# A change to a kernel

A Trainium2 kernel in raw Bass for eight cores. Each change is traced through the code before it is run; then its result is given, and at the end why.

## The inputs

From the reference program:

~~~python
kernel_name = 'mk_seq_preln_d1_jaxref_2048_480d27'
~~~

The reference program's inputs, by name, type and shape, before any split over the cores:

~~~text
L0_attn_u: float32 [1, 8192, 2048]
L0_attn_A_factors: float32 [8, 2, 2]
L0_attn_W_b_rank: float32 [2048, 64]
L0_attn_W_b_state: float32 [64, 256]
L0_attn_W_c_rank: float32 [256, 64]
L0_attn_W_c_model: float32 [64, 2048]
L0_attn_D_vec: float32 [2048]
L0_ffn_gate_w: int32 [8192, 2048]
L0_ffn_gate_scale: float32 [8192]
L0_ffn_up_w: int32 [8192, 2048]
L0_ffn_up_scale: float32 [8192]
L0_ffn_down_w: int32 [2048, 8192]
L0_ffn_down_scale: float32 [2048]
~~~

## The kernel

This version passes the check below. Parts that the changes do not touch are left out, as marked.

~~~python
import numpy as np
import concourse.bass as bass
import concourse.mybir as mybir
from concourse.bass_utils import run_bass_kernel_spmd
from contextlib import ExitStack
F32 = mybir.dt.float32
BF16 = mybir.dt.bfloat16
F16 = mybir.dt.float16
U8 = mybir.dt.uint8
AF = mybir.ActivationFunctionType
ALU = mybir.AluOpType
NCORE = 8
T = 1024
H = 512
KC = 16
D = 2048
NG = 4
NP = 8
UG = 3 * NP
NU = NG * UG
WB = NP * 128
NX = 8
NR = 3
NW = 3
EPS = 1e-5
LAG = 7
def build_nc():
    nc = bass.Bass("TRN2", target_bir_lowering=False)
    u_in = nc.dram_tensor("u_in", [D, T], F32, kind="ExternalInput")
    w_d = nc.dram_tensor("w_d", [NU, 128, 4 * WB], U8, kind="ExternalInput")
    wbr_d = nc.dram_tensor("wbr_d", [128, KC * 64], F32, kind="ExternalInput")
    wcmt_d = nc.dram_tensor("wcmt_d", [128, KC * 64], F32, kind="ExternalInput")
    wbs_d = nc.dram_tensor("wbs_d", [64, 256], F32, kind="ExternalInput")
    wcr_d = nc.dram_tensor("wcr_d", [128, 128], F32, kind="ExternalInput")
    wcm_d = nc.dram_tensor("wcm_d", [64, D], F32, kind="ExternalInput")
    dv_d = nc.dram_tensor("dv_d", [128, KC], F32, kind="ExternalInput")
    dvr_d = nc.dram_tensor("dvr_d", [1, D], F32, kind="ExternalInput")
    af_d = nc.dram_tensor("af_d", [1, 32], F32, kind="ExternalInput")
    gsc_d = nc.dram_tensor("gsc_d", [128, 64], F32, kind="ExternalInput")
    usc_d = nc.dram_tensor("usc_d", [128, 64], F32, kind="ExternalInput")
    dsc_d = nc.dram_tensor("dsc_d", [128, KC], F32, kind="ExternalInput")
    out_d = nc.dram_tensor("out_d", [D, T], F32, kind="ExternalOutput")
    ctx = ExitStack()
    sb = lambda name, shape, dt: ctx.enter_context(nc.sbuf_tensor(name, shape, dt))
    sem = lambda name: ctx.enter_context(nc.semaphore(name))
    with nc.sbuf_tensor("xln", [128, KC * T], BF16) as xln:
# ... lines 47 to 49 left out
    sbe = lambda name, shape, dt: early.enter_context(nc.sbuf_tensor(name, shape, dt))
    with nc.sbuf_tensor("xu", [128, 3 * T], F16) as xu:
        pass
    xsq = sbe("xsq", [128, 4 * T], BF16)
    t3c = sbe("t3c", [128, D], BF16)
    rows = sbe("rows", [35, T], F32)
    cf = sbe("cf", [128, 2 * T], F16)
    early.close()
# ... lines 58 to 63 left out
    p1_sb = sbe("p1_sb", [64, T], BF16)
    g2_sb = sbe("g2_sb", [128, T], BF16)
    e_sb = sbe("e_sb", [128, T], BF16)
    early.close()
    w2 = sb("w2", [128, 7 * WB], F16)
    w_sb = (w0, w1, w2)
    with nc.sbuf_tensor("x_sb", [128, KC * T], F32) as x_sb:
# ... lines 71 to 74 left out
    with nc.sbuf_tensor("wt_sb", [128, 8 * 64], BF16) as wt_sb:
# ... lines 76 to 78 left out
    q2_sb = sbe("q2_sb", [64, 256], F32)
    qt_sb = sbe("qt_sb", [128, 128], F32)
    wcr_sb = sbe("wcr_sb", [128, 128], F32)
    onesf = sbe("onesf", [128, 128], F32)
    ident = sbe("ident", [128, 128], F32)
    identb = sbe("identb", [128, 128], BF16)
    identh = sbe("identh", [128, 128], F16)
    wbr_f = sbe("wbr_f", [128, KC * 64], F32)
    wcm_f = sbe("wcm_f", [128, KC * 64], F32)
    wsum = sbe("wsum", [128, 64], F32)
    r2b = sbe("r2b", [128, T], BF16)
    early.close()
    ts0 = sb("ts0", [128, 4 * H], F32)
# ... lines 92 to 97 left out
    af_sb = sb("af_sb", [64, 32], F32)
    g_sb = sb("g_sb", [64, 128], BF16)
    m_sb = sb("m_sb", [64, 64], BF16)
    sel = sb("sel", [128, 2], BF16)
    wc = sb("wc", [128, KC * 4], BF16)
    dv_sb = sb("dv_sb", [128, KC], F32)
# ... lines 104 to 107 left out
    sm = sb("sm", [128, 12 * 8], F32)
    rcol = sb("rcol", [128, 3 * 8], BF16)
    t3x = sb("t3x", [128, T], BF16)
    t3w = sb("t3w", [65, D], BF16)
    zx = sb("zx", [65, T], BF16)
    r1b = sb("r1b", [128, T], BF16)
    xs = sb("xs", [128, T], F32)
    eps_sb = sb("eps_sb", [128, 1], F32)
    n128 = sb("n128", [128, 1], F32)
    bank = [ctx.enter_context(nc.psum_tensor(f"bank{i}", [128, T], F32)) for i in range(4)]
    PA, PQ, PX, PS = bank
    Y = (PX, PS)
    PB = ((bank[0][:, 0:H], bank[0][:, H:T], bank[1][:, 0:H], bank[1][:, H:T]),
# ... lines 121 to 134 left out
    zero_set = sem("zero_set")
    wt_zero = sem("wt_zero")
    bfly = sem("bfly")
    wbr_sum = sem("wbr_sum")
# ... lines 139 to 146 left out
    wdv_mm = sem("wdv_mm")
    wdv_cent = sem("wdv_cent")
    dvc_done = sem("dvc_done")
    dsum_done = sem("dsum_done")
    dsum_mm = sem("dsum_mm")
    ndm_done = sem("ndm_done")
    t3c_mm = sem("t3c_mm")
    t3c_cp = sem("t3c_cp")
    m_mm = sem("m_mm")
    m_cp = sem("m_cp")
    qt_mm = sem("qt_mm")
    qt_cp = sem("qt_cp")
    gw_mm = sem("gw_mm")
    gw_cp = sem("gw_cp")
    x_cast = sem("x_cast")
    x_sq = sem("x_sq")
# ... lines 163 to 165 left out
    p1s_cp = [sem("p1s_cp0"), sem("p1s_cp1")]
    rowa_cp = sem("rowa_cp")
    rowc_cp = sem("rowc_cp")
    g_mm = sem("g_mm")
    g2_cp = [sem("g2_cp0"), sem("g2_cp1")]
    zx_cp = sem("zx_cp")
    mg_mm = sem("mg_mm")
    e_done = sem("e_done")
    st_mm = sem("st_mm")
    es_mm = sem("es_mm")
    stat = sem("stat")
    var1 = sem("var1")
    ln_done = sem("ln_done")
    r_done = sem("r_done")
    var2 = sem("var2")
    rc_done = sem("rc_done")
    wt_done = sem("wt_done")
    r1_mm = sem("r1_mm")
    r1_cp = sem("r1_cp")
    r2_mm = sem("r2_mm")
    r2_cp = sem("r2_cp")
    sa_mm = sem("sa_mm")
    sx_mm = sem("sx_mm")
# ... lines 189 to 233 left out
    def xk(k, lo=0, hi=T):
        return x_sb[:, k * T + lo:k * T + hi]
    def tile8(a):
        return a.rearrange("p (t c) -> p t c", t=8)
    def sm8(i):
        return sm[:, i * 8:(i + 1) * 8]
    def res_chunk(n):
        gr, what, j = unit(n)
        ci = NP * gr + j - 1
        return ci if what == 0 and 0 <= ci < KC else None
    def xlnk(k, lo=0, hi=T):
        return xln[:, k * T + lo:k * T + hi]
    def xhk(k):
        return xh[:, k * T:(k + 1) * T]
    def half(hh):
        return hh * H, (hh + 1) * H
    def unit(n):
        gr, i = divmod(n + 2, UG)
        if i < 2 * NP:
            return gr, i % 2, i // 2
        return gr, 2, i - 2 * NP
    def c11_count(n):
        gr, what, j = unit(n)
        return 2 * NP * gr + (NP if what == 2 else 0) + j
    def pair_tiles(gr, j):
        return 2 * NP * gr + j, 2 * NP * gr + NP + j
    A11, A12, A22, S3, S1, S2, S4 = range(7)
    def wblk(n, b):
        return w_sb[(n + 2) % NW][:, b * WB:(b + 1) * WB]
    def wk(n, b, k):
        return w_sb[(n + 2) % NW][:, b * WB + k * 128:b * WB + (k + 1) * 128]
    B11, T3, B21, B22, T1, T2, T4 = range(7)
    def hk(b, j):
        return hb[:, (b * NP + j) * H:(b * NP + j + 1) * H]
    def xk16(b, k):
        if b < T1:
            o = ((b // 2) * NP + k) * T + (b % 2) * H
            return xh[:, o:o + H]
        o = ((b - T1) * NP + k) * H
        return xt[:, o:o + H]
    def xall(b):
        if b < T1:
            v = xh[:, (b // 2) * NP * T:(b // 2 + 1) * NP * T]
            v = v.rearrange("p (k s) -> p k s", s=T)
            return v[:, :, (b % 2) * H:(b % 2 + 1) * H]
        v = xt[:, (b - T1) * NP * H:(b - T1 + 1) * NP * H]
        return v.rearrange("p (k s) -> p k s", s=H)
    C11, U2, P1, U3 = range(4)
    def ts(n, i):
        return ts_sb[n % 2][:, i * H:(i + 1) * H]
    def sg(i):
        return sg_sb[:, i * H:(i + 1) * H]
    with nc.Block() as blk:
        @blk.sync
        def _(y):
            y.dma_start(wbr_f[:, :], wbr_d[:, :]).then_inc(wbr_in, 16)
            per = KC // NX
            for q in range(NX):
                y.dma_start(x_v[:, per * q:per * (q + 1), :],
                            u_v[:, per * q:per * (q + 1), :]).then_inc(x_in[q], 16)
                if q == 0:
                    y.dma_start(wcm_f[:, :], wcmt_d[:, :]).then_inc(wcm_in, 16)
            for u in range(NR):
                y.dma_start(raw_sb[u][:, :], w_d[u, :, :]).then_inc(raw_in[u], 16)
            for c in range(KC):
                y.wait_ge(x_in[c * NX // KC], 16)
                y.dma_start(out_v[:, c, :], xk(c)).then_inc(x1_st, 16)
# ... lines 301 to 327 left out
        def _(g):
            g.memset(t3c[64:128, :], 0.0).then_inc(zero_set, 1)
            g.wait_ge(zero_set, 1)
            g.memset(t3c[96:97, :], 1.0).then_inc(zero_set, 1)
            g.memset(rows[:, :], 0.0).then_inc(zero_set, 1)
            g.dma_start(gs_sb[:, :], gsc_d[:, :]).then_inc(scl_in, 16)
            g.dma_start(us_sb[:, :], usc_d[:, :]).then_inc(scl_in, 16)
            g.dma_start(ds_sb[:, :], dsc_d[:, :]).then_inc(scl_in, 16)
            g.wait_ge(ones_set, 1)
            g.wait_ge(zero_set, 3)
            g.affine_select(ident[:, :], onesf[:, :], pattern=[[1, 128]], base=0,
                            channel_multiplier=-1, compare_op=ALU.is_equal,
                            fill=0.0).then_inc(ident_set, 1)
            g.dma_start(t3c[64:65, :], dvr_d[:, :]).then_inc(t3c_in, 16)
            qs = (q0_sb, q1_sb)
            def butterfly(lvl):
                a, b = 1 << lvl, 128 >> lvl
                def v4(q):
                    return q[:, :].rearrange("p (a i b) -> p a i b", a=a, i=2, b=b)
                def fac(i):
                    col = lvl * 4 + 2 * i
                    f = af_sb[:, col:col + 2].unsqueeze(1).unsqueeze(3)
                    return f.to_broadcast([64, a, 2, b])
                src, dst, tmp = v4(qs[lvl % 2]), v4(qs[(lvl + 1) % 2]), v4(q2_sb)
                if lvl > 0:
                    g.wait_ge(bfly, 3 * lvl)
                g.tensor_mul(dst, src[:, :, 0:1, :].to_broadcast([64, a, 2, b]), fac(0)).then_inc(bfly, 1)
                g.tensor_mul(tmp, src[:, :, 1:2, :].to_broadcast([64, a, 2, b]), fac(1)).then_inc(bfly, 1)
                g.wait_ge(bfly, 3 * lvl + 2)
                g.tensor_add(dst, dst, tmp).then_inc(bfly, 1)
            g.wait_ge(af_in, 32)
            for lvl in range(8):
                butterfly(lvl)
            g.dma_start(t3w[0:64, :], wcm_d[:, :]).then_inc(t3w_in, 16)
            g.dma_start(t3w[64:65, :], dvr_d[:, :]).then_inc(t3w_in, 16)
            g.wait_ge(qt_mm, 1)
            g.memset(wt_sb[:, :], 0.0).then_inc(wt_zero, 1)
            g.wait_ge(raw_in[0], 16)
            for b in range(4):
                g.tensor_scalar_add(wblk(-2, b), raw_sb[0][:, b * WB:(b + 1) * WB],
                                    -128.0).then_inc(conv0[0], 1)
            g.wait_ge(x1_st, 16 * KC)
            for n in range(NU - 3):
                gr, what, c = unit(n)
                ci = res_chunk(n)
                if ci is not None:
# ... lines 374 to 392 left out
        def _(t):
            t.wait_ge(ones_set, 1)
            t.wait_ge(wbr_sum, 1)
            t.matmul(PS[:, 0:64], onesf[:, :], wsum[:, :], start=True, stop=True).then_inc(wbr_mm, 1)
            def wcm_mean():
                t.wait_ge(wcm_sum, 1)
                t.matmul(PS[:, H:H + 64], onesf[:, :], wsum[:, :],
                         start=True, stop=True).then_inc(wcm_mm, 1)
            def wdv_mean():
                t.wait_ge(dsum_done, 2)
                t.matmul(PS[:, 64:66], onesf[:, :], dsum[:, :],
                         start=True, stop=True).then_inc(dsum_mm, 1)
                t.wait_ge(wdv_sum, 1)
                t.matmul(PS[:, H + 64:H + 128], onesf[:, :], wsum[:, :],
                         start=True, stop=True).then_inc(wdv_mm, 1)
            def t3c_tiles(half_of):
                t.wait_ge(idents_cp, 2)
                t.wait_ge(wq1_done, 1)
                t.wait_ge(ndm_done, 1)
                t.wait_ge(wdv_cent, 1)
                if half_of > 0:
                    t.wait_ge(t3c_cp, half_of)
                for i in range(8):
                    k = 8 * half_of + i
                    mm = t.matmul(PS[0:64, i * 128:(i + 1) * 128], wb[:, k * 128 + 64:(k + 1) * 128],
                                  identb[:, :], start=True, stop=True)
                mm.then_inc(t3c_mm, 1)
            def gram():
                t.wait_ge(t3c_cp, 2)
                for k in range(KC):
                    w = wb[:, k * 128 + 64:(k + 1) * 128]
                    mm = t.matmul(PS[0:64, 0:64], w, w, start=(k == 0), stop=(k == KC - 1))
                mm.then_inc(m_mm, 1)
            def state_t():
                t.wait_ge(ident_set, 1)
                t.wait_ge(bfly, 24)
                t.matmul(PS[:, H:H + 64], q0_sb[:, 0:128], ident[0:64, 0:64],
                         start=True, stop=True)
                t.matmul(PS[:, H + 64:H + 128], q0_sb[:, 128:256], ident[0:64, 0:64],
                         start=True, stop=True).then_inc(qt_mm, 1)
            def state_g():
                t.wait_ge(att_in, 16)
                t.wait_ge(qt_cp, 1)
                t.matmul(PS[0:64, H:H + 64], qt_sb[:, 0:64], wcr_sb[:, 0:64],
                         start=True, stop=False)
                t.matmul(PS[0:64, H:H + 64], qt_sb[:, 64:128], wcr_sb[:, 64:128],
                         start=False, stop=True).then_inc(gw_mm, 1)
            def pass_b(k):
                for hh in range(2):
                    lo, hi = half(hh)
                    mm = t.matmul(PQ[:, lo:hi], wb[:, k * 128:(k + 1) * 128], xlnk(k, lo, hi),
                                  start=(k == 0), stop=(k == KC - 1))
                mm.then_inc(b_mm, 1)
            for k in range(KC):
                st, sp = (k == 0), (k == KC - 1)
                sq = (k % 4) * T
                t.wait_ge(x_cast, k + 1)
                if k == 0:
                    t.wait_ge(wbr_cent, 1)
                    t.wait_ge(dvc_done, 4)
                if k == LAG:
                    t.wait_ge(wdv_cent, 1)
                for hh in range(2):
                    lo, hi = half(hh)
                    mm = t.matmul(PA[:, lo:hi], wa[:, k * 128:(k + 1) * 128], xlnk(k, lo, hi),
                                  start=st, stop=sp)
                mm.then_inc(a_mm, 1)
                t.wait_ge(x_sq, k + 1)
                for hh in range(2):
                    lo, hi = half(hh)
                    mm = t.matmul(PX[0:3, lo:hi], wc[:, k * 4:k * 4 + 3], xsq[:, sq + lo:sq + hi],
                                  start=st, stop=sp)
                mm.then_inc(c_mm, 1)
                if k == 1:
                    wcm_mean()
                if k == 5:
                    wdv_mean()
                if k == 7:
                    t3c_tiles(0)
                if k == 9:
                    t3c_tiles(1)
                if k == 11:
                    gram()
                if k == 12:
                    state_t()
                if k == 14:
                    state_g()
                if k >= LAG:
                    pass_b(k - LAG)
            for k in range(KC - LAG, KC - 5):
                pass_b(k)
            t.wait_ge(gw_cp, 2)
            t.wait_ge(m_cp, 1)
            for hh in range(2):
                lo, hi = half(hh)
                t.wait_ge(p1s_cp[hh], 1)
                t.matmul(PS[:, lo:hi], g_sb[:, :], p1_sb[:, lo:hi],
                         start=True, stop=True).then_inc(g_mm, 1)
            for k in range(KC - 5, KC):
                pass_b(k)
            for hh in range(2):
                lo, hi = half(hh)
                t.wait_ge(g2_cp[hh], 1)
                t.matmul(PQ[0:64, lo:hi], m_sb[:, :], g2_sb[0:64, lo:hi], start=False, stop=True,
                         skip_group_check=True).then_inc(mg_mm, 1)
            t.wait_ge(rowa_cp, 1)
            t.wait_ge(rowc_cp, 1)
            for i in range(8):
                mm = t.matmul(PA[:, i * 35:(i + 1) * 35], rows[:, i * 128:(i + 1) * 128],
                              ident[0:35, 0:35], start=True, stop=True)
            mm.then_inc(st_mm, 1)
            t.wait_ge(e_done, 2)
            for i in range(8):
                mm = t.matmul(PA[:, H + i * 2:H + i * 2 + 2], e_sb[:, i * 128:(i + 1) * 128],
                              sel[:, :], start=True, stop=True)
            mm.then_inc(es_mm, 1)
            def spread(ps, of, mm_sem):
                for i in range(8):
                    mm = t.matmul(ps[:, i * 128:(i + 1) * 128], of(i), identb[:, :],
                                  start=True, stop=True)
                    if i == 3:
                        mm.then_inc(mm_sem, 1)
                mm.then_inc(mm_sem, 1)
            def idle_work(n):
                for i in range(n):
                    t.matmul(PA[:, 0:H], identb[:, :], xlnk(i, 0, H), start=True, stop=True)
            t.wait_ge(rc_done, 1)
            spread(PQ, lambda i: rcol[:, i:i + 1].to_broadcast([128, 128]), r1_mm)
            idle_work(6)
            t.wait_ge(rc_done, 2)
            spread(PX, lambda i: rcol[:, 8 + i:9 + i].to_broadcast([128, 128]), r2_mm)
            t.wait_ge(wt_done, 1)
            spread(PS[0:64, :], lambda i: rcol[:, 16 + i:17 + i].to_broadcast([128, 64]), sa_mm)
            t.wait_ge(wt_done, 3)
            spread(PS[64:128, :], lambda i: wt_sb[:, i * 64:(i + 1) * 64], sx_mm)
            idle_work(12)
            t.wait_ge(t3c_in, 16)
            def ymm(k):
                t.wait_ge(xu_done, k + 1)
                if k == 0:
                    t.wait_ge(t3x_done, 3)
                    t.wait_ge(r2_cp, 2)
                if k >= 2:
                    t.wait_ge(xln_done, k - 1)
                for hh in range(2):
                    lo, hi = half(hh)
                    t.matmul(Y[k % 2][:, lo:hi], t3c[0:97, k * 128:(k + 1) * 128], t3x[0:97, lo:hi],
                             start=True, stop=False)
                    mm = t.matmul(Y[k % 2][:, lo:hi], identh[:, :],
                                  xu[:, (k % 3) * T + lo:(k % 3) * T + hi], start=False, stop=True)
                mm.then_inc(y_mm, 1)
            def std(k, u):
                for i in range(4):
                    lo, hi = half(i % 2)
                    b = (A11, A12, S3, A22)[2 * (i // 2) + k // NP]
                    mm = t.matmul(PB[u][i], wk(u - 2, b, k % NP), xh[:, k * T + lo:k * T + hi],
                                  start=(k == 0), stop=(k == KC - 1))
                    if k == KC - 1:
                        mm.then_inc((std_gate, std_up)[u], 1)
                return mm
            for k in range(KC + 1):
                if k < KC:
                    ymm(k)
                if k >= 1:
                    t.wait_ge(xln_done, k)
                    if k == 1:
                        t.wait_ge(conv0[0], 4)
                        t.wait_ge(r1_cp, 2)
                    std(k - 1, 0)
            t.wait_ge(conv0[1], 4)
            for k in range(KC):
                mm = std(k, 1)
                if k == NP - 1:
                    mm.then_inc(std_half, 1)
            for n in range(NU - 2):
                gr, what, j = unit(n)
                BA, BB, BC, BD = PB[n % 2]
# ... lines 570 to 617 left out
                for k in range(NP):
                    mm = t.matmul(BA, wk(n, A12, k), mv(B21, k), start=False, stop=(k == NP - 1),
                                  skip_group_check=True)
                mm.then_inc(p2_mm, 1)
                ci = res_chunk(n)
                if ci is not None:
# ... lines 624 to 628 left out
                    for hh in range(2):
                        lo, hi = half(hh)
                        t.matmul(PB[(n + 1 + hh) % 2][1], t3w[:, ci * 128:(ci + 1) * 128],
                                 zx[:, lo:hi], start=True, stop=True).then_inc(res_mm, 1)
                t.wait_ge(u3_done, n + 1)
                if fresh:
# ... lines 635 to 637 left out
                for k in range(NP):
                    mm = t.matmul(BD, wk(n, A22, k), mv(T4, k), start=False, stop=(k == NP - 1),
                                  skip_group_check=True)
                mm.then_inc(p4_mm, 1)
                t.wait_ge(c22_done, n + 1)
                t.wait_ge(s_done, 4 * n + 4)
                for k in range(NP):
                    mm = t.matmul(BC, wk(n, S4, k), mv(B22, k), start=False, stop=(k == NP - 1),
                                  skip_group_check=True)
                mm.then_inc(p3_mm, 1)
        @blk.scalar
        def _(s):
            s.dma_start(dv_sb[:, :], dv_d[:, :]).then_inc(dv_in, 16)
            s.dma_start(af_sb[:, :], af_d[0:1, :].to_broadcast([64, 32])).then_inc(af_in, 16)
            s.dma_start(q0_sb[:, :], wbs_d[:, :]).then_inc(af_in, 16)
            s.dma_start(wcr_sb[:, :], wcr_d[:, :]).then_inc(att_in, 16)
            s.wait_ge(ones_set, 3)
            for k in range(KC):
                s.wait_ge(x_in[k * NX // KC], 16)
                if k >= 4:
                    s.wait_ge(c_mm, k - 3)
                s.activation(xsq[:, (k % 4) * T:(k % 4 + 1) * T], xk(k),
                             AF.Square).then_inc(x_sq, 1)
                if k in (9, 11):
                    i = (k - 9) // 2
                    s.wait_ge(t3c_mm, i + 1)
                    s.copy(t3c[0:64, i * T:(i + 1) * T], PS[0:64, :]).then_inc(t3c_cp, 1)
            def convert0(b):
                s.wait_ge(raw_in[1], 16)
                s.activation(wblk(-1, b), raw_sb[1][:, b * WB:(b + 1) * WB], AF.Identity,
                             bias=n128[:, :]).then_inc(conv0[1], 1)
            def rstd(i, var_sem):
                s.wait_ge(var_sem, 1)
                s.activation(sm8(8 + i), sm8(3 if i == 0 else 7), AF.Ln,
                             bias=eps_sb[:, :]).then_inc(ln_done, 1)
                s.wait_ge(ln_done, i + 1)
                s.activation(sm8(10 + i), sm8(8 + i), AF.Exp, scale=-0.5).then_inc(r_done, 1)
            s.wait_ge(a_mm, KC)
            s.copy(p1_sb[:, 0:H], PA[0:64, 0:H]).then_inc(p1s_cp[0], 1)
            s.wait_ge(p1s_cp[1], 1)
            s.copy(rows[0:3, :], PA[64:67, :]).then_inc(rowa_cp, 1)
            s.wait_ge(g_mm, 1)
            s.copy(g2_sb[:, 0:H], PS[:, 0:H]).then_inc(g2_cp[0], 1)
            rstd(0, var1)
            for hh in range(2):
                lo, hi = half(hh)
                s.wait_ge(r1_mm, hh + 1)
                s.copy(r1b[:, lo:hi], PQ[:, lo:hi]).then_inc(r1_cp, 1)
            rstd(1, var2)
            s.wait_ge(r2_mm, 1)
            s.copy(r2b[:, 0:H], PX[:, 0:H]).then_inc(r2_cp, 1)
            s.wait_ge(sx_mm, 2)
            s.copy(t3x[64:128, :], PS[64:128, :]).then_inc(t3x_done, 1)
            for k in range(KC):
                s.wait_ge(y_mm, k + 1)
                s.copy(xhk(k), Y[k % 2][:, :]).then_inc(xln_done, 1)
                if k == 1:
                    s.copy(zx[0:64, :], g2_sb[0:64, :]).then_inc(zx_cp, 1)
                if k == 4:
                    s.activation(zx[64:65, :], rows[0:1, :], AF.Identity, scale=-1.0).then_inc(zx_cp, 1)
                if k % 4 == 3:
                    convert0(k // 4)
            s.wait_ge(scl_in, 48)
            s.wait_ge(x1_st, 16 * KC)
            def convert(n, b):
                if b == 0:
                    s.wait_ge(raw_in[(n + 2) % NR], 16 * ((n + 2) // NR + 1))
                    if n >= NW:
                        s.wait_ge(p3_mm, n - NW + 1)
                    elif n == 1:
                        s.wait_ge(std_gate, 4)
                    elif n == 2:
                        s.wait_ge(std_up, 4)
                s.activation(w_sb[(n + 2) % NW][:, b * WB:(b + 2) * WB],
                             raw_sb[(n + 2) % NR][:, b * WB:(b + 2) * WB], AF.Identity,
                             bias=n128[:, :]).then_inc(conv, 1)
# ... lines 714 to 722 left out
            for n in range(NU - 2):
                gr, what, j = unit(n)
                BA = PB[n % 2][0]
                s.wait_ge(p1_mm, n + 1)
                if n >= 2:
# ... lines 728 to 731 left out
                    if pwhat == 2:
                        s.wait_ge(out_st[n % 2], 32 * (4 * pgr + pj // 2 + 1))
                s.copy(ts(n, P1), BA).then_inc(p1_cp, 1)
                if n + 2 < NU - 2:
                    convert(n + 2, 0)
# ... lines 737 to 758 left out
        def _(v):
            v.memset(onesf[:, :], 1.0).then_inc(ones_set, 1)
            v.memset(eps_sb[:, :], EPS)
            v.memset(n128[:, :], -128.0)
            v.memset(sel[:, :], 0.0)
            wa_v = wa[:, :].rearrange("p (k r) -> p k r", r=128)
            wb_v = wb[:, :].rearrange("p (k r) -> p k r", r=128)
# ... lines 766 to 769 left out
            v.drain()
            v.memset(sel[0:64, 0:1], 2.0 / D)
            v.memset(sel[64:128, 1:2], 1.0 / D)
            v.memset(wa_v[:, :, 64:65], 1.0 / D)
            v.memset(wc_v[:, :, 0:1], 1.0 / D)
            v.drain().then_inc(ones_set, 2)
            def stack_sum(src, sem_of):
                v.tensor_reduce(wsum[:, :], src[:, :].rearrange("p (k r) -> p r k", r=64),
                                axis=mybir.AxisListType.X, op=ALU.add).then_inc(sem_of, 1)
            def centre(dst, src, lo, sem_of):
                v.scalar_tensor_tensor(dst, PS[:, lo:lo + 64].unsqueeze(1).to_broadcast([128, KC, 64]),
                                       -1.0 / D, src, ALU.mult, ALU.add).then_inc(sem_of, 1)
            def cast(k):
                v.wait_ge(x_in[k * NX // KC], 16)
                v.tensor_copy(xlnk(k), xk(k)).then_inc(x_cast, 1)
# ... lines 785 to 795 left out
                                op=ALU.add).then_inc(dsum_done, 1)
            v.wait_ge(wbr_mm, 1)
            centre(wa_v[:, :, 0:64], wbr_v, 0, wbr_cent)
            v.wait_ge(ident_set, 1)
            v.tensor_copy(identb[:, :], ident[:, :]).then_inc(idents_cp, 1)
            v.tensor_copy(identh[:, :], ident[:, :]).then_inc(idents_cp, 1)
            cast(0)
            cast(1)
            v.wait_ge(wcm_in, 16)
            stack_sum(wcm_f, wcm_sum)
            cast(2)
            v.wait_ge(wcm_mm, 1)
            centre(wcm_v, wcm_v, H, wcm_cent)
            cast(3)
            v.wait_ge(wcm_cent, 1)
            v.tensor_copy(wb_v[:, :, 64:128], wcm_v).then_inc(wq1_done, 1)
            v.wait_ge(wq1_done, 1)
            v.tensor_mul(wcm_v, wcm_v,
                         dv_sb[:, :].unsqueeze(2).to_broadcast([128, KC, 64])).then_inc(wdv_done, 1)
            cast(4)
            v.wait_ge(wdv_done, 1)
            stack_sum(wcm_f, wdv_sum)
            cast(5)
            v.wait_ge(dsum_mm, 1)
            v.tensor_scalar_mul(ndm[:, :], PS[:, 64:66], -1.0).then_inc(ndm_done, 1)
            v.wait_ge(wdv_mm, 1)
            centre(wb_v[:, :, 0:64], wcm_v, H + 64, wdv_cent)
            for k in range(6, KC):
                cast(k)
                if k == 13:
                    v.wait_ge(m_mm, 1)
                    v.tensor_scalar_mul(m_sb[:, :], PS[0:64, 0:64], 0.5).then_inc(m_cp, 1)
                if k == 14:
                    v.wait_ge(qt_mm, 1)
                    v.tensor_copy(qt_sb[:, :], PS[:, H:H + 128]).then_inc(qt_cp, 1)
            v.wait_ge(gw_mm, 1)
            for i in range(2):
                v.tensor_copy(g_sb[:, i * 64:(i + 1) * 64], PS[0:64, H:H + 64]).then_inc(gw_cp, 1)
            v.wait_ge(a_mm, KC)
            v.tensor_copy(p1_sb[:, H:T], PA[0:64, H:T]).then_inc(p1s_cp[1], 1)
            v.wait_ge(c_mm, KC)
            v.tensor_copy(rows[32:35, :], PX[0:3, :]).then_inc(rowc_cp, 1)
            v.wait_ge(g_mm, 2)
            v.tensor_copy(g2_sb[:, H:T], PS[:, H:T]).then_inc(g2_cp[1], 1)
            for hh in range(2):
                lo, hi = half(hh)
                v.wait_ge(g2_cp[hh], 1)
                v.wait_ge(mg_mm, hh + 1)
                v.tensor_mul(e_sb[:, lo:hi], PQ[:, lo:hi], g2_sb[:, lo:hi]).then_inc(e_done, 1)
            m0, e1, e2, s0, f1, f2 = [tile8(st6[:, :])[:, :, i] for i in (0, 1, 2, 32, 33, 34)]
            tok = PA[:, H:H + 16].rearrange("p (t c) -> p t c", t=8)
            gyy, gxy = tok[:, :, 0], tok[:, :, 1]
            zm, v1, vv, r1, r2 = sm8(1), sm8(3), sm8(7), sm8(10), sm8(11)
            a0, a1, a2, a3 = sm8(0), sm8(4), sm8(5), sm8(6)
            mu, mr = sm8(2), sm8(6)
            def after(i):
                v.wait_ge(stat, i)
            v.wait_ge(st_mm, 1)
            v.tensor_copy(st6[:, :], PA[:, 0:280]).then_inc(stat, 1)
            after(1)
            v.tensor_mul(a0, m0, m0).then_inc(stat, 1)
# ... lines 857 to 869 left out
            after(7)
            v.tensor_mul(a2, a2, m0).then_inc(stat, 1)
            after(9)
            v.tensor_sub(a1, f1, a1).then_inc(stat, 1)
            after(10)
            v.tensor_sub(a2, f2, a2).then_inc(stat, 1)
            v.wait_ge(es_mm, 1)
            after(11)
            v.tensor_add(a1, gxy, a1).then_inc(stat, 1)
            after(12)
            v.tensor_sub(a2, a2, a3).then_inc(stat, 1)
            v.wait_ge(r_done, 1)
            v.tensor_copy(rcol[:, 0:8], r1).then_inc(rc_done, 1)
            after(14)
            v.tensor_add(a2, gyy, a2).then_inc(stat, 1)
            v.tensor_mul(mu, zm, r1).then_inc(stat, 1)
            after(15)
            v.tensor_mul(vv, a2, r1).then_inc(stat, 1)
            v.tensor_mul(mr, m0, r1).then_inc(stat, 1)
            after(17)
            v.scalar_tensor_tensor(vv, a1, 2.0, vv, ALU.mult, ALU.add).then_inc(stat, 1)
            after(16)
            v.tensor_add(mu, mu, m0).then_inc(stat, 1)
            after(19)
            v.tensor_mul(vv, vv, r1).then_inc(stat, 1)
            after(21)
            v.wait_ge(var1, 1)
            v.tensor_add(vv, vv, v1).then_inc(stat, 1)
            after(22)
            v.tensor_scalar_max(vv, vv, 0.0).then_inc(var2, 1)
            v.wait_ge(r1_cp, 2)
            def coef(k):
                v.tensor_scalar(cf[:, (k % 2) * T:(k % 2 + 1) * T], r1b[:, :], dv_sb[:, k:k + 1], 1.0,
                                ALU.mult, ALU.add).then_inc(cf_done, 1)
            def xuk(k):
                return xu[:, (k % 3) * T:(k % 3 + 1) * T]
            coef(0)
            v.wait_ge(r_done, 2)
            v.tensor_copy(rcol[:, 8:16], r2).then_inc(rc_done, 1)
            v.tensor_mul(rcol[:, 16:24], r1, r2).then_inc(wt_done, 1)
            wt_v = tile8(wt_sb[:, :])
            v.wait_ge(wt_zero, 1)
            v.scalar_tensor_tensor(wt_v[:, :, 0:1], mr.unsqueeze(2), -1.0, r2.unsqueeze(2),
                                   ALU.mult, ALU.mult).then_inc(wt_done, 1)
            v.scalar_tensor_tensor(wt_v[:, :, 32:33], mu.unsqueeze(2), -1.0, r2.unsqueeze(2),
                                   ALU.mult, ALU.mult).then_inc(wt_done, 1)
            v.wait_ge(r2_mm, 2)
            v.tensor_copy(r2b[:, H:T], PX[:, H:T]).then_inc(r2_cp, 1)
            v.wait_ge(r2_cp, 2)
            v.tensor_mul(xuk(0), xlnk(0), r2b[:, :]).then_inc(xr_done, 1)
            for hh in range(2):
                lo, hi = half(hh)
                v.wait_ge(sa_mm, hh + 1)
                v.tensor_mul(t3x[0:64, lo:hi], PS[0:64, lo:hi],
                             g2_sb[0:64, lo:hi]).then_inc(t3x_done, 1)
            for k in range(1, KC + 1):
                if k < KC:
                    if k >= 3:
                        v.wait_ge(y_mm, k - 2)
                    v.tensor_mul(xuk(k), xlnk(k), r2b[:, :]).then_inc(xr_done, 1)
                    if k >= 2:
                        v.wait_ge(xu_done, k - 1)
# ... lines 932 to 936 left out
            def x_sum(o, a, op, b):
                v.tensor_tensor(xall(o), xall(a), xall(b), op).then_inc(xt_done, 1)
            def w_s1(n):
                v.wait_ge(conv, 2 * (n + 1))
                v.tensor_add(wblk(n, S1), wblk(n, S3), wblk(n, A22)).then_inc(s_done, 1)
            def w_s3(n):
                v.tensor_sub(wblk(n, S3), wblk(n, A11), wblk(n, S3)).then_inc(s_done, 1)
            def w_s2(n):
                v.wait_ge(s_done, 4 * n + 1)
                v.tensor_sub(wblk(n, S2), wblk(n, S1), wblk(n, A11)).then_inc(s_done, 1)
            def w_s4(n):
                v.wait_ge(s_done, 4 * n + 3)
                v.tensor_sub(wblk(n, S4), wblk(n, A12), wblk(n, S2)).then_inc(s_done, 1)
            def h_tile(o, j, src, m, i):
                v.scalar_tensor_tensor(hk(o, j), src, us_sb[:, m:m + 1], sg(i),
                                       ALU.mult, ALU.mult).then_inc(h_done, 1)
            def h_sums(gr, j):
                n0 = NP * gr + j
                v.wait_ge(h_done, 4 * (n0 + 1))
                v.tensor_sub(hk(T1, j), hk(T3, j), hk(B11, j)).then_inc(t_done, 1)
                v.tensor_sub(hk(T3, j), hk(B22, j), hk(T3, j)).then_inc(t_done, 1)
                v.wait_ge(t_done, 4 * n0 + 1)
                v.tensor_sub(hk(T2, j), hk(B22, j), hk(T1, j)).then_inc(t_done, 1)
                v.wait_ge(t_done, 4 * n0 + 3)
                v.tensor_sub(hk(T4, j), hk(B21, j), hk(T2, j)).then_inc(t_done, 1)
# ... lines 962 to 980 left out
            def last_add(o, src, c, sem_of):
                v.scalar_tensor_tensor(sg(o), src, ds_sb[:, c:c + 1], sg(o),
                                       ALU.mult, ALU.add).then_inc(sem_of, 1)
            def last_unit(n):
                BA, BB, BC, BD = PB[n % 2]
# ... lines 986 to 1006 left out
            for n in range(NU - 2):
                gr, what, j = unit(n)
                BA, BB, BC, BD = PB[n % 2]
# ... lines 1010 to 1051 left out
                if ci is not None:
                    v.wait_ge(xs_in, 16 * (ci + 1))
                    for hh in range(2):
                        lo, hi = half(hh)
                        v.wait_ge(res_mm, 2 * ci + hh + 1)
                        v.scalar_tensor_tensor(xs[:, lo:hi], xs[:, lo:hi], dv_sb[:, ci:ci + 1],
# ... lines 1058 to 1067 left out
                if ci is not None:
                    for hh in range(2):
                        lo, hi = half(hh)
                        v.wait_ge(res_rd, 2 * ci + hh + 1)
                        v.tensor_mul(xs[:, lo:hi], xs[:, lo:hi], r1b[:, lo:hi]).then_inc(res_done, 1)
                if what == 1:
                    v.wait_ge(silu_done, 3 * (hb_n - 1) + 3)
# ... lines 1075 to 1079 left out
_NC_CACHE = None
def kernel(L0_attn_u, L0_attn_A_factors, L0_attn_W_b_rank, L0_attn_W_b_state,
# ... lines 1082 to 1090 left out
    def lobyte(a):
        return np.ascontiguousarray(
            a.view(np.uint8).reshape(a.shape + (4,))[..., 0])
    def blocks(a, rows, rows2, lo, mid, hi):
        def blk(r, lo, hi):
            return a[r * 128:(r + 1) * 128, lo:hi].reshape(128, NP, 128).transpose(2, 1, 0)
        four = [blk(rows, lo, mid), blk(rows, mid, hi), blk(rows2, mid, hi), blk(rows2, lo, mid)]
        return np.stack(four, axis=1).reshape(128, 4 * WB)
    gate, up, down = lobyte(gate), lobyte(up), lobyte(down)
# ... lines 1100 to 1105 left out
        lo = 2 * WB * gr
# ... lines 1107 to 1125 left out
    if _NC_CACHE is None:
        _NC_CACHE = build_nc()
# ... lines 1128 to 1144 left out
~~~

## The check

Each version is built for the chip and then run in the instruction-level simulator with its race detector on. The run must end, and the outputs must be finite and agree with the reference within bounds. A version can fail by a data race, a semaphore race, a deadlock, NaN or inf, wrong values, a read of memory that it has not written, or a refusal by the build. The simulator fills memory that was never written with NaN and refuses most reads of bytes that still belong to an earlier tile.

## Change 1, to the kernel above

~~~diff
--- before.py
+++ after.py
@@ -23,7 +23,7 @@
 NR = 3
 NW = 3
 EPS = 1e-5
-LAG = 7
+BK = 11
 def build_nc():
     nc = bass.Bass("TRN2", target_bir_lowering=False)
     u_in = nc.dram_tensor("u_in", [D, T], F32, kind="ExternalInput")
@@ -291,7 +291,7 @@
             for q in range(NX):
                 y.dma_start(x_v[:, per * q:per * (q + 1), :],
                             u_v[:, per * q:per * (q + 1), :]).then_inc(x_in[q], 16)
-                if q == 0:
+                if q == 1:
                     y.dma_start(wcm_f[:, :], wcmt_d[:, :]).then_inc(wcm_in, 16)
             for u in range(NR):
                 y.dma_start(raw_sb[u][:, :], w_d[u, :, :]).then_inc(raw_in[u], 16)
@@ -360,10 +360,11 @@
                 butterfly(lvl)
             g.dma_start(t3w[0:64, :], wcm_d[:, :]).then_inc(t3w_in, 16)
             g.dma_start(t3w[64:65, :], dvr_d[:, :]).then_inc(t3w_in, 16)
-            g.wait_ge(qt_mm, 1)
-            g.memset(wt_sb[:, :], 0.0).then_inc(wt_zero, 1)
             g.wait_ge(raw_in[0], 16)
             for b in range(4):
+                if b == 2:
+                    g.wait_ge(qt_mm, 1)
+                    g.memset(wt_sb[:, :], 0.0).then_inc(wt_zero, 1)
                 g.tensor_scalar_add(wblk(-2, b), raw_sb[0][:, b * WB:(b + 1) * WB],
                                     -128.0).then_inc(conv0[0], 1)
             g.wait_ge(x1_st, 16 * KC)
@@ -426,6 +427,7 @@
             def state_t():
                 t.wait_ge(ident_set, 1)
                 t.wait_ge(bfly, 24)
+                t.wait_ge(t3c_cp, 2)
                 t.matmul(PS[:, H:H + 64], q0_sb[:, 0:128], ident[0:64, 0:64],
                          start=True, stop=True)
                 t.matmul(PS[:, H + 64:H + 128], q0_sb[:, 128:256], ident[0:64, 0:64],
@@ -450,8 +452,6 @@
                 if k == 0:
                     t.wait_ge(wbr_cent, 1)
                     t.wait_ge(dvc_done, 4)
-                if k == LAG:
-                    t.wait_ge(wdv_cent, 1)
                 for hh in range(2):
                     lo, hi = half(hh)
                     mm = t.matmul(PA[:, lo:hi], wa[:, k * 128:(k + 1) * 128], xlnk(k, lo, hi),
@@ -463,24 +463,26 @@
                     mm = t.matmul(PX[0:3, lo:hi], wc[:, k * 4:k * 4 + 3], xsq[:, sq + lo:sq + hi],
                                   start=st, stop=sp)
                 mm.then_inc(c_mm, 1)
-                if k == 1:
+                if k == 3:
                     wcm_mean()
-                if k == 5:
+                if k == 7:
                     wdv_mean()
-                if k == 7:
+                if k >= BK:
+                    if k == BK:
+                        t.wait_ge(wdv_cent, 1)
+                    pass_b(2 * (k - BK))
+                    pass_b(2 * (k - BK) + 1)
+                if k == 12:
                     t3c_tiles(0)
-                if k == 9:
-                    t3c_tiles(1)
-                if k == 11:
-                    gram()
-                if k == 12:
-                    state_t()
-                if k == 14:
-                    state_g()
-                if k >= LAG:
-                    pass_b(k - LAG)
-            for k in range(KC - LAG, KC - 5):
-                pass_b(k)
+            bk = 2 * (KC - BK)
+            t3c_tiles(1)
+            pass_b(bk)
+            pass_b(bk + 1)
+            state_t()
+            pass_b(bk + 2)
+            state_g()
+            pass_b(bk + 3)
+            gram()
             t.wait_ge(gw_cp, 2)
             t.wait_ge(m_cp, 1)
             for hh in range(2):
@@ -488,24 +490,19 @@
                 t.wait_ge(p1s_cp[hh], 1)
                 t.matmul(PS[:, lo:hi], g_sb[:, :], p1_sb[:, lo:hi],
                          start=True, stop=True).then_inc(g_mm, 1)
-            for k in range(KC - 5, KC):
+            t.wait_ge(rowa_cp, 1)
+            t.wait_ge(rowc_cp, 1)
+            for i in range(8):
+                mm = t.matmul(PA[:, i * 35:(i + 1) * 35], rows[:, i * 128:(i + 1) * 128],
+                              ident[0:35, 0:35], start=True, stop=True)
+            mm.then_inc(st_mm, 1)
+            for k in range(bk + 4, KC):
                 pass_b(k)
             for hh in range(2):
                 lo, hi = half(hh)
                 t.wait_ge(g2_cp[hh], 1)
                 t.matmul(PQ[0:64, lo:hi], m_sb[:, :], g2_sb[0:64, lo:hi], start=False, stop=True,
                          skip_group_check=True).then_inc(mg_mm, 1)
-            t.wait_ge(rowa_cp, 1)
-            t.wait_ge(rowc_cp, 1)
-            for i in range(8):
-                mm = t.matmul(PA[:, i * 35:(i + 1) * 35], rows[:, i * 128:(i + 1) * 128],
-                              ident[0:35, 0:35], start=True, stop=True)
-            mm.then_inc(st_mm, 1)
-            t.wait_ge(e_done, 2)
-            for i in range(8):
-                mm = t.matmul(PA[:, H + i * 2:H + i * 2 + 2], e_sb[:, i * 128:(i + 1) * 128],
-                              sel[:, :], start=True, stop=True)
-            mm.then_inc(es_mm, 1)
             def spread(ps, of, mm_sem):
                 for i in range(8):
                     mm = t.matmul(ps[:, i * 128:(i + 1) * 128], of(i), identb[:, :],
@@ -513,14 +510,19 @@
                     if i == 3:
                         mm.then_inc(mm_sem, 1)
                 mm.then_inc(mm_sem, 1)
+            t.wait_ge(rc_done, 1)
+            spread(PX, lambda i: rcol[:, i:i + 1].to_broadcast([128, 128]), r1_mm)
+            t.wait_ge(e_done, 2)
+            for i in range(8):
+                mm = t.matmul(PA[:, H + i * 2:H + i * 2 + 2], e_sb[:, i * 128:(i + 1) * 128],
+                              sel[:, :], start=True, stop=True)
+            mm.then_inc(es_mm, 1)
             def idle_work(n):
                 for i in range(n):
                     t.matmul(PA[:, 0:H], identb[:, :], xlnk(i, 0, H), start=True, stop=True)
-            t.wait_ge(rc_done, 1)
-            spread(PQ, lambda i: rcol[:, i:i + 1].to_broadcast([128, 128]), r1_mm)
             idle_work(6)
             t.wait_ge(rc_done, 2)
-            spread(PX, lambda i: rcol[:, 8 + i:9 + i].to_broadcast([128, 128]), r2_mm)
+            spread(PQ, lambda i: rcol[:, 8 + i:9 + i].to_broadcast([128, 128]), r2_mm)
             t.wait_ge(wt_done, 1)
             spread(PS[0:64, :], lambda i: rcol[:, 16 + i:17 + i].to_broadcast([128, 64]), sa_mm)
             t.wait_ge(wt_done, 3)
@@ -531,7 +533,7 @@
                 t.wait_ge(xu_done, k + 1)
                 if k == 0:
                     t.wait_ge(t3x_done, 3)
-                    t.wait_ge(r2_cp, 2)
+                    t.wait_ge(r1_cp, 2)
                 if k >= 2:
                     t.wait_ge(xln_done, k - 1)
                 for hh in range(2):
@@ -557,7 +559,7 @@
                     t.wait_ge(xln_done, k)
                     if k == 1:
                         t.wait_ge(conv0[0], 4)
-                        t.wait_ge(r1_cp, 2)
+                        t.wait_ge(r2_cp, 2)
                     std(k - 1, 0)
             t.wait_ge(conv0[1], 4)
             for k in range(KC):
@@ -658,10 +660,6 @@
                     s.wait_ge(c_mm, k - 3)
                 s.activation(xsq[:, (k % 4) * T:(k % 4 + 1) * T], xk(k),
                              AF.Square).then_inc(x_sq, 1)
-                if k in (9, 11):
-                    i = (k - 9) // 2
-                    s.wait_ge(t3c_mm, i + 1)
-                    s.copy(t3c[0:64, i * T:(i + 1) * T], PS[0:64, :]).then_inc(t3c_cp, 1)
             def convert0(b):
                 s.wait_ge(raw_in[1], 16)
                 s.activation(wblk(-1, b), raw_sb[1][:, b * WB:(b + 1) * WB], AF.Identity,
@@ -672,8 +670,13 @@
                              bias=eps_sb[:, :]).then_inc(ln_done, 1)
                 s.wait_ge(ln_done, i + 1)
                 s.activation(sm8(10 + i), sm8(8 + i), AF.Exp, scale=-0.5).then_inc(r_done, 1)
+            def t3c_copy(i):
+                s.wait_ge(t3c_mm, i + 1)
+                s.copy(t3c[0:64, i * T:(i + 1) * T], PS[0:64, :]).then_inc(t3c_cp, 1)
+            t3c_copy(0)
             s.wait_ge(a_mm, KC)
             s.copy(p1_sb[:, 0:H], PA[0:64, 0:H]).then_inc(p1s_cp[0], 1)
+            t3c_copy(1)
             s.wait_ge(p1s_cp[1], 1)
             s.copy(rows[0:3, :], PA[64:67, :]).then_inc(rowa_cp, 1)
             s.wait_ge(g_mm, 1)
@@ -682,10 +685,10 @@
             for hh in range(2):
                 lo, hi = half(hh)
                 s.wait_ge(r1_mm, hh + 1)
-                s.copy(r1b[:, lo:hi], PQ[:, lo:hi]).then_inc(r1_cp, 1)
+                s.copy(r1b[:, lo:hi], PX[:, lo:hi]).then_inc(r1_cp, 1)
             rstd(1, var2)
             s.wait_ge(r2_mm, 1)
-            s.copy(r2b[:, 0:H], PX[:, 0:H]).then_inc(r2_cp, 1)
+            s.copy(r2b[:, 0:H], PQ[:, 0:H]).then_inc(r2_cp, 1)
             s.wait_ge(sx_mm, 2)
             s.copy(t3x[64:128, :], PS[64:128, :]).then_inc(t3x_done, 1)
             for k in range(KC):
@@ -799,49 +802,44 @@
             v.wait_ge(ident_set, 1)
             v.tensor_copy(identb[:, :], ident[:, :]).then_inc(idents_cp, 1)
             v.tensor_copy(identh[:, :], ident[:, :]).then_inc(idents_cp, 1)
-            cast(0)
-            cast(1)
+            for k in range(4):
+                cast(k)
             v.wait_ge(wcm_in, 16)
             stack_sum(wcm_f, wcm_sum)
-            cast(2)
+            cast(4)
             v.wait_ge(wcm_mm, 1)
             centre(wcm_v, wcm_v, H, wcm_cent)
-            cast(3)
+            cast(5)
             v.wait_ge(wcm_cent, 1)
             v.tensor_copy(wb_v[:, :, 64:128], wcm_v).then_inc(wq1_done, 1)
             v.wait_ge(wq1_done, 1)
             v.tensor_mul(wcm_v, wcm_v,
                          dv_sb[:, :].unsqueeze(2).to_broadcast([128, KC, 64])).then_inc(wdv_done, 1)
-            cast(4)
+            cast(6)
             v.wait_ge(wdv_done, 1)
             stack_sum(wcm_f, wdv_sum)
-            cast(5)
+            cast(7)
+            cast(8)
+            cast(9)
             v.wait_ge(dsum_mm, 1)
             v.tensor_scalar_mul(ndm[:, :], PS[:, 64:66], -1.0).then_inc(ndm_done, 1)
             v.wait_ge(wdv_mm, 1)
             centre(wb_v[:, :, 0:64], wcm_v, H + 64, wdv_cent)
-            for k in range(6, KC):
+            for k in range(10, KC):
                 cast(k)
-                if k == 13:
-                    v.wait_ge(m_mm, 1)
-                    v.tensor_scalar_mul(m_sb[:, :], PS[0:64, 0:64], 0.5).then_inc(m_cp, 1)
-                if k == 14:
-                    v.wait_ge(qt_mm, 1)
-                    v.tensor_copy(qt_sb[:, :], PS[:, H:H + 128]).then_inc(qt_cp, 1)
-            v.wait_ge(gw_mm, 1)
-            for i in range(2):
-                v.tensor_copy(g_sb[:, i * 64:(i + 1) * 64], PS[0:64, H:H + 64]).then_inc(gw_cp, 1)
             v.wait_ge(a_mm, KC)
             v.tensor_copy(p1_sb[:, H:T], PA[0:64, H:T]).then_inc(p1s_cp[1], 1)
             v.wait_ge(c_mm, KC)
             v.tensor_copy(rows[32:35, :], PX[0:3, :]).then_inc(rowc_cp, 1)
+            v.wait_ge(qt_mm, 1)
+            v.tensor_copy(qt_sb[:, :], PS[:, H:H + 128]).then_inc(qt_cp, 1)
+            v.wait_ge(gw_mm, 1)
+            for i in range(2):
+                v.tensor_copy(g_sb[:, i * 64:(i + 1) * 64], PS[0:64, H:H + 64]).then_inc(gw_cp, 1)
+            v.wait_ge(m_mm, 1)
+            v.tensor_scalar_mul(m_sb[:, :], PS[0:64, 0:64], 0.5).then_inc(m_cp, 1)
             v.wait_ge(g_mm, 2)
             v.tensor_copy(g2_sb[:, H:T], PS[:, H:T]).then_inc(g2_cp[1], 1)
-            for hh in range(2):
-                lo, hi = half(hh)
-                v.wait_ge(g2_cp[hh], 1)
-                v.wait_ge(mg_mm, hh + 1)
-                v.tensor_mul(e_sb[:, lo:hi], PQ[:, lo:hi], g2_sb[:, lo:hi]).then_inc(e_done, 1)
             m0, e1, e2, s0, f1, f2 = [tile8(st6[:, :])[:, :, i] for i in (0, 1, 2, 32, 33, 34)]
             tok = PA[:, H:H + 16].rearrange("p (t c) -> p t c", t=8)
             gyy, gxy = tok[:, :, 0], tok[:, :, 1]
@@ -873,13 +871,18 @@
             v.tensor_sub(a1, f1, a1).then_inc(stat, 1)
             after(10)
             v.tensor_sub(a2, f2, a2).then_inc(stat, 1)
+            v.wait_ge(r_done, 1)
+            v.tensor_copy(rcol[:, 0:8], r1).then_inc(rc_done, 1)
+            for hh in range(2):
+                lo, hi = half(hh)
+                v.wait_ge(g2_cp[hh], 1)
+                v.wait_ge(mg_mm, hh + 1)
+                v.tensor_mul(e_sb[:, lo:hi], PQ[:, lo:hi], g2_sb[:, lo:hi]).then_inc(e_done, 1)
             v.wait_ge(es_mm, 1)
             after(11)
             v.tensor_add(a1, gxy, a1).then_inc(stat, 1)
             after(12)
             v.tensor_sub(a2, a2, a3).then_inc(stat, 1)
-            v.wait_ge(r_done, 1)
-            v.tensor_copy(rcol[:, 0:8], r1).then_inc(rc_done, 1)
             after(14)
             v.tensor_add(a2, gyy, a2).then_inc(stat, 1)
             v.tensor_mul(mu, zm, r1).then_inc(stat, 1)
@@ -914,7 +917,7 @@
             v.scalar_tensor_tensor(wt_v[:, :, 32:33], mu.unsqueeze(2), -1.0, r2.unsqueeze(2),
                                    ALU.mult, ALU.mult).then_inc(wt_done, 1)
             v.wait_ge(r2_mm, 2)
-            v.tensor_copy(r2b[:, H:T], PX[:, H:T]).then_inc(r2_cp, 1)
+            v.tensor_copy(r2b[:, H:T], PQ[:, H:T]).then_inc(r2_cp, 1)
             v.wait_ge(r2_cp, 2)
             v.tensor_mul(xuk(0), xlnk(0), r2b[:, :]).then_inc(xr_done, 1)
             for hh in range(2):
~~~

### Trace

1. Hunks in order.
 - `LAG` becomes `BK = 11`.
 - Sync: the `wcm_f` load moves from after q=0 to after q=1.
 - GpSimd: wait `qt_mm` and the `wt_sb` memset move between blocks 1 and 2 of `conv0[0]`.
 - PE `state_t`: gains `t3c_cp` 2.
 - PE main loop: `wcm_mean` at k=3, `wdv_mean` at 7, two `pass_b` per trip from 11, `t3c_tiles(0)` at 12. `t3c_tiles(1)`, `state_t`, `state_g` and `gram` come after the loop.
 - PE tail: the `rows` transposes (PA, `st_mm`) move before the last `pass_b`. The r1 spread goes to PX and precedes `es_mm`; the r2 spread goes to PQ. `ymm` waits `r1_cp`, `std` waits `r2_cp`.
 - Scalar: `t3c` copies leave the square loop; r1b reads PX, r2b reads PQ.
 - DVE: casts are regrouped, the qt/g/m copies move after `rowc_cp`, `e_sb` moves after the first `rcol` copy, and r2b's upper half reads PQ.

2. `LAG`: both printed uses are gone. Whether a left-out line names it cannot be seen; nothing printed does.

3. Does DVE/PE traffic in the loop cycle? DVE casts 0..3, then waits `wcm_in`, sums, casts 4, waits `wcm_mm`. PE at k=3 needs `x_cast` 4 and `x_sq` 4, then `wcm_sum`: all present. DVE casts 5 and 6, issues `wdv_sum`, casts 7, 8, 9, then waits `dsum_mm`. PE at k=7 needs `x_cast` 8, which precedes that wait. `wdv_cent` precedes cast 10, and PE wants it at k=11 after `x_cast` 12. No cycle.

4. `wsum` is reused: the wcm sum follows DVE's wait on `wbr_mm`, and the wdv sum follows its wait on `wcm_mm`. PS banks: `wcm_mean` writes the upper bank, while the wbr read was in the lower and closed by `wbr_cent` at k=0. `wdv_mean` writes lower columns 64:66 and then the upper bank; DVE's upper-bank read (`wcm_cent`) precedes `wdv_sum`. DVE may read PS 64:66 while PE writes the upper bank. Different banks, so no collision under the Trainium skill's PSUM page, which counts clashes by bank and quadrant.

5. `pass_b` indices: k=11 gives 0,1; 12 gives 2,3; 15 gives 8,9. `bk = 2*(16-11)` = 10, so the tail runs 10, 11, 12, 13, and `range(bk + 4, KC)` gives 14, 15. Every k occurs once in order, start at 0, stop at 15. Nothing else starts a group in PQ before `mg_mm`, so the `start=False` addition still finds its bits set.

6. Scalar versus PE around `t3c`: square 15 waits `c_mm` 12, reached at PE k=11, so all squares finish without `t3c_mm`. `t3c_tiles(0)` at k=12 waits `ndm_done` and `wdv_cent`, the last DVE reads of PS. `t3c_copy(0)` then runs; `t3c_tiles(1)` waits `t3c_cp` 1. Scalar next waits `a_mm` 16 (k=15 issued before `t3c_tiles(1)`), copies `p1_sb`, then `t3c_copy(1)` waits `t3c_mm` 2. PE does `pass_b(10)`, `pass_b(11)` and then holds at `t3c_cp` 2. Suspicion: does `state_t` overwrite the upper PS bank under that copy? Closed by `t.wait_ge(t3c_cp, 2)`, which formerly came from `gram`.

7. `state_t` -> `qt_mm` -> DVE `qt_cp`. Before it DVE waits `a_mm` 16 and `c_mm` 16, both set by k=15. `state_g` waits `qt_cp` before rewriting the upper bank. `gram` writes the lower bank while DVE reads `gw` from the upper one. DVE then copies m after `m_mm`. PE waits `gw_cp` 2 and `m_cp` 1 before the g matmuls fill both banks. DVE's order qt, gw, m is PE's order too.

8. PA: DVE copies its upper bank into `p1_sb`, Scalar its lower, and `rows[0:3]` waits `p1s_cp[1]`. The transposes into PA[:, 0:280] wait `rowa_cp` and `rowc_cp`, with both `p1s_cp` already awaited by the g loop. Scalar reaches `rowa_cp` before its wait on `g_mm`, so no cycle.

9. DVE tail: `g2_cp[1]`, then `st_mm`, which no longer needs `mg_mm`. The statistics lead to `var1` (its line is left out; it formerly preceded the `es_mm` wait, and `rstd(0)` needs it). Scalar's `rstd(0)` follows `g2_cp[0]` and gives `r_done` 1, then DVE `rcol[:, 0:8]`, `rc_done` 1. Next come the `e_sb` products, which wait `g2_cp` and `mg_mm`; PE reaches `mg_mm` without `rc_done`. PE then waits `rc_done` 1, spreads, and waits `e_done` 2. DVE waits `es_mm` only after `e_done`. The chain has one direction. No `stat` increment moved, so the `after` counts keep their meaning.

10. Is PX free for the r1 spread? Its earlier contents are `PX[0:3]`, read by the copy that increments `rowc_cp`, awaited by PE. Meanwhile DVE reads PQ for `e_sb`: other banks. `r1_mm` 1 fires at i=3 with the lower bank finished; Scalar reads that while PE fills the upper.

11. `es_mm` writes PA's upper bank; `idle_work(6)` writes its lower one, where DVE's `st6` copy read. That copy completed through `stat` 1 before the later `e_done`. DVE reads `gxy` and `gyy` from the upper bank, which `idle_work` leaves alone. PQ's r2 spread follows `e_done` 2, so `e_sb` has finished reading it.

12. `ymm(0)` writes PX. Its last reader is the r1b copy, closed by `t.wait_ge(r1_cp, 2)`. `ymm(1)` writes PS, closed by `t3x_done` 3. `std(0, 0)` writes PA and PQ (`PB[0]`); PQ's readers are Scalar and DVE r2b copies, closed by `t.wait_ge(r2_cp, 2)` at k=1. The `tok` reads of PA feed `vv`, `var2`, `r_done` 2 and hence `rc_done` 2, awaited.

13. GpSimd: `wt_sb` shares early space, evidently with `q0_sb`, so its memset must follow `state_t`'s read; `qt_mm` still stands before it. The first two `wblk(-2, b)` writes now may run before `qt_mm`. Could `w0` cover something read up to then? Its allocation line is left out. It precedes `w2`, and every neighbouring early buffer (such as `t3c`, `rows`, `g2_sb`) is read later than the old conv0 start too, so an overlap there would already have clashed. `raw_in[0]` still covers the source.

14. GpSimd's `qt_mm` wait cannot cycle: `bfly` 24 is finished earlier in its queue, and PE wants `conv0[0]` 4, and DVE `wt_zero`, only after `state_t`. `xu` shares space with `xsq`, but its first write comes after `rowc_cp`, which waits `c_mm` 16.

15. No fault was found. The riskiest new access is the first Y tile into PX, just read for r1b, closed by `t.wait_ge(r1_cp, 2)`; next is `std` into PQ, closed by `r2_cp`. What remains open are left-out allocation lines and a possible hidden `LAG`. The forecast is a pass.

Verdict before the run: it passes the check (chance of passing: 88 in 100).

### Result

The version passed the check. It also gave the right result on a Trainium2 chip.

## Why change 1 passed

A near version failed with a data race:

~~~text
PsumBankConflict: PSUM bank conflict (core 0): DVE READ(bank3) and the earlier PE WRITE(bank3) both use PSUM bank 6, partitions 0-31, and nothing orders them: the earlier instruction is PE instruction #133 and engine DVE is only synchronized with PE instructions through #132.
Prior Instruction I-764 :  PE Matmult out=[dt.float32@bank3_set:[[1024, 128], [1, 512]]] in=[dt.bfloat16@p1_sb_set:[[1024, 64], [1, 512]], dt.bfloat16@g_sb_set:[[128, 64], [1, 128]]] start_tensor_calc=True stop_tensor_calc=True tile_size=(64, 128) tile_position=(0, 0)  update:S[g_mm]++1
[cut]
~~~

From that version to this one:

~~~diff
--- before.py
+++ after.py
@@ -485,4 +485,5 @@
             gram()
             t.wait_ge(gw_cp, 2)
+            t.wait_ge(m_cp, 1)
             for hh in range(2):
                 lo, hi = half(hh)
@@ -498,5 +499,4 @@
             for k in range(bk + 4, KC):
                 pass_b(k)
-            t.wait_ge(m_cp, 1)
             for hh in range(2):
                 lo, hi = half(hh)
~~~

The change moves `gram()` to just before the g matmuls and moves the DVE copy `v.tensor_scalar_mul(m_sb[:, :], PS[0:64, 0:64], 0.5)` after the `gw_cp` copies. That copy reads columns 0:64 of PS, in its lower bank, which `gram()` filled. The first g matmul writes `PS[:, 0:H]`, the same bank.

`t.wait_ge(gw_cp, 2)` cannot cover the read, because DVE issues both `gw_cp` copies before it. `p1s_cp[0]` comes from Scalar and says nothing of it. Only `t.wait_ge(m_cp, 1)` ahead of the loop holds PE until the read has completed.

The near version put that wait after the last `pass_b` calls. Its message names a PE write with inputs `p1_sb` and `g_sb` over 512 columns of `bank3`, updating `g_mm`, against a DVE read of the same bank. The DVE instruction is not printed, but the only line that differs is the place of the `m_cp` wait, and the `m_sb` copy alone raises `m_cp`. That copy is synchronised through `m_mm` only to the last matmul of `gram()`, which by the printed code is the 132nd that PE issues; the first g matmul is the 133rd.

The rule comes from the message, and the Trainium skill's PSUM page agrees: two engines on one bank and quadrant must be ordered. In the kernel before the change the same wait stood there, and the copy ran at cast 13.

The trace in hindsight. The forecast was right. Step 7 decided it: it orders DVE's reads as qt, gw, m and closes the last two with `gw_cp` 2 and `m_cp` 1 before the g matmuls.

Step 2 is false in "both printed uses are gone": besides its definition, `LAG` stood in four places, `k == LAG`, `k >= LAG`, `k - LAG` and `KC - LAG`; all four are removed.

Step 15 ranked the PX and PQ handovers as riskiest and left out the `m_cp` wait that the near version shows to be decisive.

Step 13 rested on unprinted allocation lines and inferred the overlap of `wt_sb` with `q0_sb`; step 9 on the unprinted `var1` line. The pass settles the doubts about a hidden `LAG` and these allocations for this version.

To carry over. When a PSUM read on one engine is moved close to the next matmul into that bank and quadrant, check that something the matmul waits for shows that read complete, such as a semaphore raised by that read itself or by a later compute instruction of the same engine, and not only an earlier instruction of that engine.
